# A change to a kernel

A Trainium2 kernel in raw Bass. Each change is traced through the code before it is run; then its result is given, and at the end why.

## The inputs

From the reference program:

~~~python
kernel_name = 'mk_decoder_postln_d2_seqx_r4_49c775'
~~~

The reference program's inputs, by name, type and shape:

~~~text
x: float32 [16, 128, 256]
ctx_1024: float32 [16, 128, 256]
L0_attn_w1_w: float32 [256, 256]
L0_attn_w1_b: float32 [256]
L0_attn_v1_w: float32 [256, 256]
L0_attn_v1_b: float32 [256]
L0_attn_w2_w: float32 [256, 256]
L0_attn_w2_b: float32 [256]
L0_attn_conv_w: float32 [256, 1, 3]
L0_attn_A: float32 [256, 16]
L0_attn_B_ssm: float32 [256, 16]
L0_attn_C_ssm: float32 [256, 16]
L0_attn_D_ssm: float32 [256]
L0_xattn_Wq: float32 [256, 256]
L0_xattn_Wk: float32 [256, 256]
L0_xattn_Wv: float32 [256, 256]
L0_xattn_Wo: float32 [256, 256]
L0_xattn_bo: float32 [256]
L0_ffn_Wr: float32 [256, 16]
L0_ffn_br: float32 [16]
L0_ffn_W1: float32 [16, 256, 1024]
L0_ffn_b1: float32 [16, 1024]
L0_ffn_W2: float32 [16, 1024, 256]
L0_ffn_b2: float32 [16, 256]
L1_attn_ln1_g: float32 [256]
L1_attn_ln1_b: float32 [256]
L1_attn_Wk: float32 [256, 256]
L1_attn_Wv: float32 [256, 256]
L1_attn_Wr: float32 [256, 256]
L1_attn_Wo: float32 [256, 256]
L1_attn_time_decay: float32 [256]
L1_attn_time_first: float32 [256]
L1_attn_mix_k: float32 [256]
L1_attn_mix_v: float32 [256]
L1_attn_mix_r: float32 [256]
L1_attn_ln2_g: float32 [256]
L1_attn_ln2_b: float32 [256]
L1_attn_Wfk: float32 [256, 1024]
L1_attn_Wfv: float32 [1024, 256]
L1_attn_Wfr: float32 [256, 256]
L1_xattn_gamma_x: float32 [256]
L1_xattn_beta_x: float32 [256]
L1_xattn_gamma_l: float32 [256]
L1_xattn_beta_l: float32 [256]
L1_xattn_Wq: float32 [256, 512]
L1_xattn_Wkv: float32 [256, 1024]
L1_xattn_Wo: float32 [512, 256]
L1_ffn_gate_weight: float32 [32, 256]
L1_ffn_gate_bias: float32 [32]
L1_ffn_w_gate: float32 [32, 256, 128]
L1_ffn_w_up: float32 [32, 256, 128]
L1_ffn_w_down: float32 [32, 128, 256]
L1_ffn_shared_w_gate: float32 [256, 128]
L1_ffn_shared_w_up: float32 [256, 128]
L1_ffn_shared_w_down: float32 [128, 256]
L1_ffn_anchor_w_gate: float32 [16, 256, 64]
L1_ffn_anchor_w_up: float32 [16, 256, 64]
L1_ffn_anchor_w_down: float32 [16, 64, 256]
~~~

## The kernel

This version passes the check below. Parts that the changes do not touch are left out, as marked.

~~~python
from collections import deque
from contextlib import ExitStack, contextmanager
import numpy as np
import concourse.bass as bass
from concourse import mybir
ALU = mybir.AluOpType
ACT = mybir.ActivationFunctionType
AX = mybir.AxisListType
F32 = mybir.dt.float32
F16 = mybir.dt.float16
I32 = mybir.dt.int32
U32 = mybir.dt.uint32
NBT = 16
UNITS = ((0, 2), (2, 2), (4, 2), (6, 2), (8, 2), (10, 2), (12, 2), (14, 1), (15, 1))
ROOMS = (0, 1, 2, 0, 1, 2, 0, 1, 2)
FLOOR = 43264
D = 256
EPS = 1e-5
NT0 = 47
NT1 = 127
NTA = 32
LIKELY0 = 41
LIKELY1 = 114
ROW0 = 2048 + 2048 + 8
# ... lines 25 to 30 stand in the diff
          (("k1", 256), ("v1r", 256), ("r1", 256), ("o1", 256), ("fr", 256), ("fk", 1024)),
          (("q2", 512), ("kv2", 1024)),
          (("r0", 16), ("sg", 128), ("su", 128), ("gw", 32)))
WCOLS = {}
WIDTH = []
for _i, _piece in enumerate(PIECES):
    _at = 0
    for _n, _w in _piece:
        WCOLS[_n] = (_i, _at, _w)
        _at += _w
    WIDTH.append(_at)
VEC = ["w1_b", "v1_b", "cw0", "cw1", "cw2", "Dss", "g1", "b1", "td", "tf", "mk", "mv", "mr", "g2", "b2",
       "gx", "bx", "gl", "bl"]
CST = {}
_at = 0
for _n, _w in (("ident", 128), ("tri", 128), ("ones", 128), ("iota", 128), ("iota128", 16), ("tok", 16),
               ("part", 1), ("mask", 2), ("mhalf", 16), ("less", 16), ("later", 16), ("cos", 64), ("sin", 64)):
# ... lines 48 to 50 left out
ROWS = ["w2_b", "bo", "br", "gb"]
class Engine:
    def __init__(self, sem, chained):
        self.q, self.sem, self.n, self.seen, self.chained = [], sem, 0, {}, chained
    def wait(self, *handles):
        for sem, value in handles:
            if self.seen.get(id(sem), 0) < value:
                self.seen[id(sem)] = value
                self.q.append((sem, value))
# ... lines 60 to 69 left out
    def dma(self, fn, out, in_, lane, w=(), **kw):
        self.wait(*w)
        if lane.n:
            self.wait((lane.sem, lane.n))
        lane.n += 16
        self.q.append((fn, (out, in_), kw, lane.sem, 16))
        return (lane.sem, lane.n)
# ... lines 77 to 81 left out
        self.q.append((fn, (out, None, src, bass.IndirectOffsetOnAxis(ap=idx, axis=0)), {}, lane.sem, 16))
        return (lane.sem, lane.n)
    def scatter(self, fn, dst, idx, src, lane, w=()):
        self.wait(*w)
        if lane.n:
            self.wait((lane.sem, lane.n))
        lane.n += 16
        self.q.append((fn, (dst, bass.IndirectOffsetOnAxis(ap=idx, axis=0), src, None), {}, lane.sem, 16))
        return (lane.sem, lane.n)
    def dma_at(self, index, most, size, out, src, lane, w=()):
# ... lines 92 to 95 left out
        def run(eng):
            at = eng.value_load(index, min_val=0, max_val=most)
            eng.dma_start(out, src[bass.ds(at * size, size), :]).then_inc(lane.sem, 16)
        self.q.append((run,))
        return (lane.sem, lane.n)
    def copy_at(self, index, most, size, out, src, w=()):
        self.wait(*w)
        self.n += 1
        def run(eng):
            at = eng.value_load(index, min_val=0, max_val=most)
            eng.tensor_copy(out, src[:, bass.ds(at * size, size)]).then_inc(self.sem, 1)
        self.q.append((run,))
        return (self.sem, self.n)
    def emit(self, eng, q=None):
        for item in self.q if q is None else q:
# ... lines 111 to 114 left out
            elif len(item) == 6:
                count, least, most, body, had, gets = item
                at = eng.value_load(count, min_val=0, max_val=most)
                with eng.If(at > least):
# ... lines 119 to 129 left out
class Lane:
    def __init__(self, sem):
        self.sem, self.n = sem, 0
class Slots:
    def __init__(self, items):
        self.q = deque((i, ()) for i in items)
    def get(self):
        return self.q.popleft()
    def put(self, item, *handles):
        self.q.append((item, handles))
def pipeline(items, every=1):
    live, items, n = [], deque(items), 0
    while items or live:
        if items and n % every == 0:
            live.append(items.popleft())
        live = [g for g in live if next(g, "end") != "end"]
        n += 1
def build(nc, ins, out):
    with ExitStack() as ctx:
        nsem = [0]
        def sem():
            nsem[0] += 1
            return ctx.enter_context(nc.semaphore(f"s{nsem[0]}"))
        T = Engine(sem(), False)
        V = Engine(sem(), True)
        A = Engine(sem(), False)
        G = Engine(sem(), True)
        S = Engine(sem(), False)
        v, a, p, t, s = nc.vector, nc.scalar, nc.gpsimd, nc.tensor, nc.sync
        arena = ctx.enter_context(nc.sbuf_tensor("arena", [128, 53200], F32))
        top, limit = [0], [53200]
        banks = [ctx.enter_context(nc.psum_tensor(f"bank{i}", [128, 512], F32)) for i in range(8)]
        def alloc(n):
            at = top[0]
            top[0] += (n + 15) // 16 * 16
            assert top[0] <= limit[0], top[0]
            return arena[:, at:at + n]
        def view(ap, off, dims, p0=0, p1=128):
            base = ap[p0:p1, off:off + 1]
            return bass.AP(tensor=base.tensor, offset=base.offset, ap=[list(base.ap[0])] + [list(d) for d in dims])
        def barrier():
            marks = [(e.sem, e.n) for e in (T, V, A, G)]
            for e in (T, V, A, G, S):
                e.wait(*marks)
        def mm(o, l, r, start, stop, w=(), sig=False):
            return T(t.matmul, o, l, r, start=start, stop=stop, w=w, sig=sig, skip_group_check=True)
# ... lines 176 to 178 left out
        def where_more(count, least, most, h):
            engines = (T, V, A, G, S)
# ... lines 181 to 191 left out
        X = alloc(16 * D)
        XT = alloc(2 * 2048)
        vec = alloc(2 * len(VEC))
        cst = alloc(NC)
        rows = alloc(D * len(ROWS))
# ... lines 197 to 200 left out
        wsd = alloc(D)
# ... lines 202 to 210 left out
        def wcol(name, kc, c0=0, n=None):
            i, at, width = WCOLS[name]
            n = width if n is None else n
            return W[i][:, kc * WIDTH[i] + at + c0:kc * WIDTH[i] + at + c0 + n]
# ... lines 215 to 217 left out
        def cc(name, i=0, n=None):
            at, width = CST[name]
            return cst[:, at + i:at + i + (width - i if n is None else n)]
        def row(name, dims, n=0):
            return view(rows, D * ROWS.index(name) + n, dims)
        ident = cc("ident")
        xv = ins["x"].rearrange("(g b t) f -> g t b f", g=4, b=4)
        cv = ins["ctx"].rearrange("(g b t) f -> g t b f", g=4, b=4)
        def load_w(i):
            return S.dma(s.dma_start, view(W[i], 0, [[WIDTH[i], 2], [1, WIDTH[i]]]), ins[f"w{i}"].rearrange("(k p) n -> p k n", p=128), Lane(sem()))
        h_abc = S.dma(s.dma_start, abc[:, 0:96], ins["abc"], Lane(sem()))
        h_vec = S.dma(s.dma_start, vec[:, 0:2 * len(VEC)], ins["vec"], Lane(sem()))
        h_cst = S.dma(s.dma_start, cst, ins["cst"], Lane(sem()))
        h_x, h_w = [], [None] * 5
        for g in range(4):
            h_x.append(S.dma(s.dma_start, view(X, g * 1024, [[256, 4], [1, 256]]), xv[g], Lane(sem())))
            if g == 0:
                h_w[0] = load_w(0)
        h_rows = S.dma(s.dma_start, rows, ins["rows"], Lane(sem()))
        for e in (T, V, A, G):
            e.wait(h_cst)
        ps = Slots(range(8))
        def bank(i):
            return banks[i][:, :]
        def layernorm(src, dst, nb, w=(), act=False, again=None):
            st, sw = stats.get()
            V.wait(*w, *sw)
            if act:
                A.wait(*w)
            for b in range(nb):
                V(v.bn_stats, st[:, 6 * b:6 * b + 6], src(b), free=b > 0)
            for b in range(nb):
                V(v.bn_aggr, st[:, 24 + 2 * b:26 + 2 * b], st[:, 6 * b:6 * b + 6], free=b > 0)
            ve = view(st, 25, [[2, nb]])
            h = V(v.tensor_scalar, st[:, 32:32 + nb], ve, EPS, None, ALU.add)
            hp = G(p.tensor_tensor, st[:, 40:40 + nb], st[:, 32:32 + nb], cc("mhalf", 0, nb), ALU.pow, w=[h])
            yield
            V.wait(hp)
            r = st[:, 40:40 + nb]
            if not act:
                for b in range(nb):
                    h = V(v.tensor_scalar, dst(b), src(b), st[:, 24 + 2 * b:25 + 2 * b], st[:, 40 + b:41 + b],
                          ALU.subtract, ALU.mult, free=b > 0)
                stats.put(st, h)
                return h
            h = V(v.scalar_tensor_tensor, st[:, 36:36 + nb], view(st, 24, [[2, nb]]), -1.0, r, ALU.mult, ALU.mult)
            for b in range(nb):
                h = A(a.activation, dst(b), src(b), ACT.Identity, scale=st[:, 40 + b:41 + b], bias=st[:, 36 + b:37 + b], w=[h] if not b else ())
            if again is not None:
                V(v.tensor_tensor, st[:, 44:44 + nb], r, r, ALU.mult)
                hv = V(v.tensor_scalar, st[:, 32:32 + nb], st[:, 44:44 + nb], -EPS, 1.0 + EPS, ALU.mult, ALU.add)
                hp = G(p.tensor_tensor, again, st[:, 32:32 + nb], cc("mhalf", 0, nb), ALU.pow, w=[hv])
                stats.put(st, h, hp)
                return h, hp
            stats.put(st, h)
            return h
        def scaled(src, r, dst, nb, w):
            A.wait(*w)
            for b in range(nb):
                h = A(a.activation, dst(b), src(b), ACT.Copy, scale=r[:, b:b + 1])
            return h
        def to_feature(src, w, nb=4, nk=2):
            got = []
            for kc in range(nk):
                bk, bw = ps.get()
                T.wait(*w, *bw)
                for b in range(nb):
                    h = tr(bank(bk)[:, b * 128:(b + 1) * 128], src(b, kc), ident, sig=(b == nb - 1))
# ... lines 286 to 312 left out
        for m in range(2):
            V(v.tensor_reduce, K[:, 256 * m + 127:256 * m + 255], view(P, 2048 * m, [[1, 128], [128, 16]]), AX.X, ALU.add)
            hk = V(v.tensor_tensor, K[:, 256 * m + 127:256 * m + 128], K[:, 256 * m + 127:256 * m + 128], vcol("Dss", m), ALU.add)
        h_kd = S.dma(s.dma_start, kd.rearrange("(m c) j -> c m j", m=2), view(K, 0, [[256, 2], [1, 256]]), Lane(sem()), w=[hk])
        h_pad = G(p.memset, xcT[:, 4096:4112], 0.0)
        for cb in [convbuf.get() for _ in range(3)]:
            h = G(p.memset, cb[0], 0.0)
# ... lines 320 to 322 left out
        lanes = [Lane(sem()) for _ in range(10)]
        def load_toeplitz(q):
            tb, tw = mP.get()
            got = []
            for m in range(2):
                src = bass.AP(tensor=kd.tensor, offset=(128 * m + 16 * q) * 256 + 64, ap=[[1, 64], [256, 16], [1, 128]])
                got.append(S.dma(s.dma_start, view(tb, 0, [[128, 16], [1, 128]], 64 * m, 64 * m + 64), src, lanes[(2 * q + m) % 10], w=[h_kd, *tw]))
            return tb, got
        toeplitz = deque(load_toeplitz(q) for q in range(5))
        def phase_a(g):
# ... lines 333 to 375 left out
            for half, (bk, _) in enumerate(got):
                for b in range(4):
                    for m, y2, _ in ys:
                        at = b * 128 + 64 - 64 * half
# ... lines 380 to 389 left out
        def state_space(q):
# ... lines 391 to 393 left out
            for i in range(4):
                for half in range(2):
                    for j in range(4):
                        c = 4 * i + j
                        at = (q * 16 + c) * 32 + 16 * half
# ... lines 399 to 426 left out
        h_late = [S.dma(s.dma_start, view(wo2, 0, [[256, 4], [1, 256]]), ins["wo2"].rearrange("(k p) n -> p k n", p=128), Lane(sem())),
                  S.dma(s.dma_start, view(wfv, 0, [[256, 8], [1, 256]]), ins["wfv"].rearrange("(k p) n -> p k n", p=128), Lane(sem())),
                  S.dma(s.dma_start, wsd, ins["wsd"], Lane(sem())),
                  S.dma(s.dma_start, b2r[0:16, :], ins["b2"], Lane(sem()))]
# ... lines 431 to 433 left out
        def phase_b(g):
# ... lines 435 to 438 left out
            xg = X[:, g * 1024:(g + 1) * 1024]
            hb = G(p.tensor_tensor, xg.rearrange("p (b f) -> p b f", b=4), xg.rearrange("p (b f) -> p b f", b=4), row("w2_b", [[0, 4], [1, 256]]), ALU.add, w=[h_rows, h_x[g], h_xt[g]])
            yield
            T.wait(hz)
            for b2 in range(2):
# ... lines 444 to 449 left out
                xx = X[:, g * 1024 + b2 * 512:g * 1024 + b2 * 512 + 512]
# ... lines 451 to 460 left out
        yg = Slots([held[:, i * 256:(i + 1) * 256] for i in range(8)])
        lg, pr, mi, idf, sm1 = (held[:, at:at + n] for at, n in ((0, 256), (256, 256), (512, 128), (640, 32), (672, 64)))
        OH = held[:, 736:992].bitcast(F16)
        xd0 = nc.dram_tensor("xd0", [2048, 256], F32, kind="Internal").ap()
# ... lines 465 to 467 left out
        V(v.memset, none, 0.0, free=True)
        xs1 = nc.dram_tensor("xs1", [(32 * 17 + 1) * 128, ROWX], F32, kind="Internal").ap()
        xsa = nc.dram_tensor("xsa", [(16 * 17 + 1) * 128, ROWX], F32, kind="Internal").ap()
        ys1 = nc.dram_tensor("ys1", [YS + 7 * 2048, 256], F32, kind="Internal").ap()
        fills = deque([(xsa, 2176 * e, 2176) for e in range(16)] + [(xs1, 2176 * e, 2176) for e in range(32)] + [(xsa, 16 * 2176, 128), (xs1, 32 * 2176, 128)])
        ys0 = nc.dram_tensor("ys0", [NT0 * 128, 256], F32, kind="Internal").ap()
        h_tail = S.dma(s.dma_start, ys0[LIKELY0 * 128:, :].rearrange("(p k) f -> p (k f)", p=128), view(none, 0, [[0, NT0 - LIKELY0], [1, 256]]), Lane(sem()), w=[(V.sem, V.n)])
        fl = [Lane(sem()) for _ in range(3)]
        h_fill = []
        def fill_zeros(src, width, w):
            if fills:
                dst, at, n = fills.popleft()
# ... lines 480 to 494 left out
        nlane = Lane(sem())
        h_cn = []
        sel = alloc(576)
        h_sel = S.dma(s.dma_start, sel, ins["sel"], Lane(sem()))
        clane = [Lane(sem()) for _ in range(2)]
# ... lines 500 to 525 left out
        C = [dict() for _ in range(4)]
# ... lines 527 to 531 left out
        def pre_c(g):
            c = C[g]
            cb, hc = c["ctx"]
            xg = xrow(g)
            for kc, bk, h in to_feature(lambda b, kc: xg(b)[:, kc * 128:kc * 128 + 128], [h_x1[g]]):
                hx = A(a.activation, XT[:, kc * 2048 + g * 512:kc * 2048 + g * 512 + 512], bank(bk), ACT.Copy, w=[h])
# ... lines 538 to 549 left out
            T.wait(hx, hct, h_w[1])
# ... lines 551 to 580 left out
        def norm_c(g):
            cb, hc = C[g]["ctx"]
            nb, w = cnb.get()
            V.wait(hc)
# ... lines 585 to 602 left out
        def maxima(g, b):
# ... lines 604 to 607 left out
            hs = [None] * 4
# ... lines 609 to 625 left out
        def powers(g, b, mt, hm):
# ... lines 627 to 629 left out
            hs = [None] * 4
# ... lines 631 to 671 left out
        def logits(c0, nb, name, E, hx, steps=1):
# ... lines 673 to 684 left out
        def choose_c(g):
            h_xd.append(S.dma(s.dma_start, xd0[512 * g:512 * g + 512, :].rearrange("(c p) f -> p c f", p=128), view(X, g * 1024, [[256, 4], [1, 256]]), Lane(sem()), w=[h_x1[g]]))
# ... lines 687 to 708 left out
        def post_c(g):
# ... lines 710 to 712 left out
            for b2 in range(2):
# ... lines 714 to 718 left out
                xx = X[:, g * 1024 + b2 * 512:g * 1024 + b2 * 512 + 512]
# ... lines 720 to 732 left out
        for _ in pre_c(0):
# ... lines 734 to 765 left out
        for _ in post:
            pass
        for _ in post_c(3):
# ... lines 769 to 773 left out
        def route(E, KK, NT, OH, oh_h, keep, spare, big, o):
# ... lines 775 to 809 left out
            hb = V(v.tensor_tensor, ex3, view(bank(b1), 0, [[E, 16], [1, E]]), ex3, ALU.add, w=[h])
# ... lines 811 to 860 left out
        for _ in route(16, 2, NT0, OH, h, alloc, alloc, r["big"], r):
# ... lines 862 to 876 left out
        wl = [Lane(sem()) for _ in range(8)]
        xl = [Lane(sem()) for _ in range(8)]
        yl = [Lane(sem()) for _ in range(3)]
        G.wait(r["h"], *h_xd)
# ... lines 881 to 884 left out
        def tile0(i):
# ... lines 886 to 888 left out
            hx = G.gather(p.indirect_dma_start, xt_, xd0, gidx[:, i:i + 1], xl[i % 5], w=xw)
# ... lines 890 to 894 left out
            T.wait(hx, *bw)
# ... lines 896 to 903 left out
            hb, hbw = hr.get()
            for mg in range(2):
                bk, bw = ps.get()
                T.wait(*bw)
                hs = []
# ... lines 909 to 936 left out
            h = S.dma(s.dma_start, ys0[i * 128:(i + 1) * 128, :], yb, yl[i % 3], w=[h])
# ... lines 938 to 944 left out
        cnl, kvl = [Lane(sem()) for _ in range(2)], [Lane(sem()) for _ in range(2)]
        h_kv, loaded, turning = [], [], []
        def load_cn():
            u = len(loaded)
            if u < 8:
                cb, w = cbuf.get()
                loaded.append((cb, A.dma(a.dma_start, view(cb, 0, [[256, 2], [1, 256]]), cnd[256 * u:256 * u + 256, :].rearrange("(b t) f -> t b f", b=2), cnl[u % 2], w=[*h_cn, *w])))
        def context(u):
            cb, hc = loaded[u]
            ct, cw = cnT.get()
            for kc, bk, h in to_feature(lambda b, kc: cb[:, b * 256 + kc * 128:b * 256 + kc * 128 + 128], [hc], 2):
# ... lines 956 to 960 left out
            for b in range(2):
                ob, ow = kvo.get()
                bk, bw = ps.get()
                T.wait(hl, h_w[3], *h_late, *bw)
# ... lines 965 to 970 left out
                hr_ = G(p.tensor_tensor, rb, rb, ob[:, 0:512], ALU.add, w=[h])
# ... lines 972 to 975 left out
                hv = A(a.activation, ob[:, 512:1024], bank(bk), ACT.Copy, w=[h, *ow])
# ... lines 977 to 986 left out
        def turn_keys():
# ... lines 988 to 990 left out
            for m in range(4):
                h = tr(bank(bk)[:, m * 128:(m + 1) * 128], rb[:, m * 128:(m + 1) * 128], ident, sig=(m == 3))
            rope.put(rb, h)
            hk = A(a.activation, ob[:, 0:512], bank(bk), ACT.Copy, w=[h, hr_])
            ps.put(bk, hk)
            h_kv.append(A.dma(a.dma_start, kvd[128 * n:128 * n + 128, :], ob, kvl[n % 2], w=[hk]))
            kvo.put(ob, h_kv[-1])
        ticks, units = [0], []
        def tick():
# ... lines 1000 to 1002 left out
            units[:] = [c for c in units if next(c, "end") != "end"]
# ... lines 1004 to 1008 left out
        with where_more(counts[0:1, 0:1], LIKELY0, NT0, r["hn"]):
            kept = wl
            wl, xl, yl = ([Lane(sem()) for _ in range(n)] for n in (5, 5, 3))
# ... lines 1012 to 1018 left out
        for e in (T, V, A, G):
            e.wait(*h_ys[-3:])
        G.wait(h_tail, *h_ys)
        barrier()
        cl = [Lane(sem()) for _ in range(8)]
        posi = posi0.bitcast(I32)
        def comb0(u):
            got = {}
            for b in range(2):
                c = 2 * u + b
                for kk in range(2):
                    buf, w = yg.get()
                    got[b, kk] = (buf, G.gather(p.indirect_dma_start, buf, ys0, posi[:, 2 * c + kk:2 * c + kk + 1], cl[4 * (u % 2) + 2 * b + kk], w=w))
            yield
            bk, bw = ps.get()
            T.wait(h_gt, *bw, *h_late)
# ... lines 1035 to 1037 left out
            xx = X[:, u * 512:u * 512 + 512]
            h = V(v.tensor_tensor, xx, bank(bk), xx, ALU.add, w=[h, *h_xd], free=True)
            ps.put(bk, h)
            hx = [h, h]
            for kk in range(2):
                for b in range(2):
                    c = 2 * u + b
                    buf, hb = got[b, kk]
                    hx[b] = V(v.scalar_tensor_tensor, X[:, c * 256:c * 256 + 256], buf, sbc(mx, 8 * c + kk), X[:, c * 256:c * 256 + 256], ALU.mult, ALU.add, w=[hb, hx[b]], free=True)
                    yg.put(buf, hx[b])
            yield
            rows2 = lambda b: X[:, (2 * u + b) * 256:(2 * u + b) * 256 + 256]
            return (yield from layernorm(rows2, rows2, 2, act=True, again=once[:, 2 * u:2 * u + 2]))
# ... lines 1051 to 1064 left out
        for i in range(2):
            kvo.put(XT[:, 2048 + 1024 * i:3072 + 1024 * i])
            rope.put(alloc(512))
        kvo.put(alloc(1024))
        none = alloc(ROWX)
        assert top[0] <= 48848
        V(v.memset, none, 0.0, free=True)
# ... lines 1072 to 1078 left out
        for _ in range(5):
            b, _w = XN.get()
            h = G(p.memset, b, 0.0)
            XN.put(b, h)
        def affine(src, hs, gn, bn):
            xn, xw = XN.get()
            for kc, bk, h in to_feature(src, [hs], 2):
# ... lines 1086 to 1089 left out
        def phase_e(u):
            xg = lambda b: X[:, (2 * u + b) * 256:(2 * u + b) * 256 + 256]
            xx = X[:, u * 512:u * 512 + 512]
            hx, hr2 = yield from comb0(u)
            xb, xw = xnb.get()
            h = scaled(xg, once[:, 2 * u:2 * u + 2], lambda b: xb[:, b * 256:(b + 1) * 256], 2, [hx, hr2, *xw])
            fill_zeros(none, ROWX, (V.sem, V.n))
# ... lines 1097 to 1101 left out
            hd = G(p.tensor_tensor, view(dbuf, 0, [[256, 2], [128, 2], [1, 128]]), view(xn, 1, now), view(xn, 0, now), ALU.subtract, w=[hn, *dw])
# ... lines 1103 to 1111 left out
            fill_zeros(none, ROWX, (V.sem, V.n))
            yield
            T.wait(h_w[2], *h_late)
            wkb, ww = wk.get()
            bks = []
            for (b, h), name in zip(mixed, ("k1", "v1r", "r1")):
# ... lines 1118 to 1148 left out
            fill_zeros(none, ROWX, (T.sem, T.n))
# ... lines 1150 to 1157 left out
            hi_ = V(v.tensor_tensor, xi, bank(bk), xx, ALU.add, w=[h, hx, *w])
# ... lines 1159 to 1161 left out
            h = yield from layernorm(lambda b: xi[:, b * 256:(b + 1) * 256], lambda b: xb[:, b * 256:(b + 1) * 256], 2, w=xw, act=True)
            hxx = G(p.tensor_tensor, xx, xx, xi, ALU.add, w=[hi_])
# ... lines 1164 to 1168 left out
            hs_ = G(p.tensor_tensor, view(hh, 0, [[256, 2], [128, 2], [1, 128]]), view(xn, 1, now), view(xn, 0, now), ALU.add, w=[hn, *w])
            fill_zeros(none, ROWX, (V.sem, V.n))
# ... lines 1171 to 1182 left out
            for m2 in range(4):
# ... lines 1184 to 1191 left out
                hkk = G(p.tensor_tensor, kb[:, m2 * 512:m2 * 512 + 512], rb, rb, ALU.mult, w=[hr_, *kw])
# ... lines 1193 to 1203 left out
            h3 = V(v.scalar_tensor_tensor, xx, t_, 0.5, xx, ALU.mult, ALU.add, w=[hxx])
# ... lines 1205 to 1207 left out
            yield from layernorm(xg, xg, 2, act=True, again=once[:, 2 * u:2 * u + 2])
            yield
        live, todo, n = [], deque(phase_e(u) for u in range(8)), 0
        while todo or live:
            for _ in range(2 if n < 5 else 1):
                tick()
            if todo:
                live.append(todo.popleft())
            live = [e for e in live if next(e, "end") != "end"]
# ... lines 1217 to 1219 left out
        for e in (V, A, G, S):
            e.wait(*h_kv[-2:])
        limit[0] = 53200
        top[0], limit[0] = FLOOR, 53200
        XB = Slots([alloc(6 * ROWX) for _ in range(3)])
        wd = alloc(224)
        h_wd = S.dma(s.dma_start, wd, ins["wd"], Lane(sem()))
        def chooser(nb):
            got = [alloc(n * nb) for n in (32, 32, 32, 4, 16, 16, 4, 8, 8, 6)] + [alloc(96 * nb).bitcast(F16), alloc(8 * nb).bitcast(F16)]
            return got + [alloc(192 * nb), alloc(32), alloc(nb), alloc(32 * nb), alloc(16 * nb), alloc(7 * nb)]
        rooms_at = top[0]
        rooms = [chooser(2) for _ in range(3)]
        assert top[0] - rooms_at >= 2048 + 2 * (NTA + NT1)
        tri16, ones16 = alloc(64).bitcast(F16), alloc(64).bitcast(F16)
        run = alloc(48)
# ... lines 1235 to 1240 stand in the diff
        V(v.tensor_scalar, runa, cc("iota", 0, 16), 2176.0, None, ALU.mult, free=True)
        sl = [Lane(sem()) for _ in range(7)]
        h_s1, h_sa = [], []
        top[0], limit[0] = marks[3], FLOOR
        xnb = Slots([alloc(1024) for _ in range(2)])
        LT = Slots([alloc(1024) for _ in range(2)])
        qT = Slots([alloc(2048) for _ in range(2)])
        kl = Slots([alloc(2048) for _ in range(2)])
        KV = Slots([alloc(1536) for _ in range(5)])
        sb = Slots([alloc(512) for _ in range(4)])
        pt = Slots([alloc(512) for _ in range(4)])
        sm = Slots([alloc(32) for _ in range(5)])
        oT2 = Slots([alloc(512) for _ in range(2)])
        clane2 = [Lane(sem()) for _ in range(5)]
        F = [dict() for _ in range(4)]
        FB = [dict() for _ in range(16)]
        def pre_f(g):
            c = F[g]
            xg = xrow(g)
            xb, xw = xnb.get()
            h = scaled(xg, once[:, 4 * g:4 * g + 4], lambda b: xb[:, b * 256:(b + 1) * 256], 4, xw)
# ... lines 1262 to 1265 left out
            for kc, bk, h in to_feature(lambda b, kc: xb[:, b * 256 + kc * 128:b * 256 + kc * 128 + 128], [h]):
                hl = A(a.activation, lt[:, kc * 512:kc * 512 + 512], bank(bk), ACT.Identity, scale=vcol("gl", kc), bias=vcol("bl", kc), w=[h, *lw])
# ... lines 1268 to 1270 left out
            T.wait(hl, h_w[3], *h_late)
# ... lines 1272 to 1274 left out
            for m in range(4):
# ... lines 1276 to 1279 left out
                c["hq"] = A(a.activation, q[:, m * 512:(m + 1) * 512], bank(bk), ACT.Copy, scale=0.125, w=[h, *qw])
# ... lines 1281 to 1289 left out
        def load_kv():
            n = len(got_kv)
            if n < 16:
                kv, w = KV.get()
                got_kv.append((kv, S.dma(s.dma_start, kv[:, 0:1024], kvd[128 * n:128 * n + 128, :], clane2[n % 5], w=[*h_kv, *w])))
        got_kv = []
        def keys_f(g, b):
# ... lines 1297 to 1305 left out
            c["hv"] = A(a.activation, c["kv"][:, 1024:1536], bank(bk), ACT.Copy, w=[h, c["hkx"]])
# ... lines 1307 to 1311 left out
        def scores_f(k):
# ... lines 1313 to 1319 left out
            hs = [None, None]
            for j in range(2):
                ch = 2 * hf + j
                for src, (key, step, at) in enumerate(keys):
                    for rg in range(2):
                        r64 = slice(64 * rg, 64 * rg + 64)
                        hs[rg] = mm(bank(got[rg][0])[:, j * 256 + src * 128:j * 256 + src * 128 + 128], q[r64, ch * 512 + b * 128:ch * 512 + b * 128 + 128],
                                    key[r64, ch * step + at:ch * step + at + 128], True, True, sig=(j == 1 and src == 1))
            if hf and b == 3:
                qT.put(q, *hs)
                kl.put(f["kl"], *hs)
            d["hs"] = hs
        def powers_f(k):
# ... lines 1333 to 1335 left out
            for rg in range(2):
                bk = d["banks"][rg][0]
                hm = V(v.tensor_reduce, m_[:, 2 * rg:2 * rg + 2], view(bank(bk), 0, [[256, 2], [1, 256]]), AX.X, ALU.max, negate=True, w=[d["hs"][rg], *mw], free=True)
# ... lines 1339 to 1351 left out
        def turn_f(k):
            turned = H[k]["turned"] = []
            for e, hn in H[k]["es"]:
                bk, bw = ps.get()
                T.wait(hn, *bw)
                for i in range(4):
                    h = tr(bank(bk)[:, i * 128:(i + 1) * 128], e[:, i * 128:(i + 1) * 128], ident, sig=(i == 3))
                sb.put(e, h)
                b2, bw = pt.get()
                h = A(a.activation, b2, bank(bk), ACT.Copy, w=[h, *bw])
                ps.put(bk, h)
                turned.append((b2, h))
        def values_f(k):
# ... lines 1365 to 1380 left out
            if hf:
                KV.put(c["kv"], h)
                c["ot"], tw = oT2.get()
                c["hot"] = A(a.activation, c["ot"], bank(bk), ACT.Copy, w=[h, *tw])
                ps.put(bk, c["hot"])
        ranked, scored, placed = {}, {}, {}
        def choose_f(u, c0, nb, hx):
# ... lines 1388 to 1391 left out
            bk, h = yield from logits(c0, nb, "gw", 32, hx, 2)
# ... lines 1393 to 1409 left out
            V(v.tensor_reduce, gmask[:, 0:n4], view(cmp_, 0, [[4, n4], [1, 4]]), AX.X, ALU.add)
# ... lines 1411 to 1433 left out
            for at, lhs in ((0, tri16), (192, ones16)):
                for kk in range(6):
                    mm(bank(bk)[:, at:at + 32 * nb], lhs, view(OH6h, kk * 32, [[192, nb], [1, 32]]), kk == 0, kk == 5)
                h = mm(bank(bk)[:, at + 128:at + 128 + 16 * nb], lhs, OHA[:, 0:16 * nb], True, True, sig=(at > 0))
# ... lines 1438 to 1440 left out
            t3, w1, w2 = view(wd, 14 * c0, [[14, nb], [2, 6]]), twn[:, 0:nb], twn[:, 16:16 + nb]
            scored[u] = V(v.tensor_reduce, t3, b4, AX.X, ALU.add, w=[h_wd])
            V(v.tensor_reduce, w1, t3, AX.X, ALU.add)
# ... lines 1444 to 1449 left out
            for c in range(nb):
                V(v.tensor_tensor, at1[:, 32 * c:32 * c + 32], bank(bk)[:, 32 * c:32 * c + 32], run1, ALU.add)
                V(v.tensor_tensor, ata[:, 16 * c:16 * c + 16], bank(bk)[:, 128 + 16 * c:144 + 16 * c], runa, ALU.add, free=True)
                V(v.tensor_tensor, run1, bank(bk)[:, 192 + 32 * c:224 + 32 * c], run1, ALU.add)
# ... lines 1454 to 1457 left out
            V(v.tensor_reduce, pk[:, 0:n6], view(big6, 0, [[32, n6], [1, 32]]), AX.X, ALU.add)
            V(v.tensor_reduce, pk[:, n6:7 * nb], view(ata, 0, [[16, nb], [1, 16]]), AX.X, ALU.add, free=True)
            hp = V(v.tensor_copy, pki.bitcast(I32)[:, 7 * c0:7 * c0 + 7 * nb], pk[:, 0:7 * nb])
            yield
            placing.append(place(c0, nb, hx, hp, placed[u]))
            if u < len(UNITS) - 1:
                yield from placing[-1]
        placing = []
        def place(c0, nb, hx, hp, ht):
            at = pki.bitcast(I32)[:, 7 * c0:7 * c0 + 7 * nb]
            if not c0:
                G.wait(*h_fill)
            xg = X[:, 256 * c0:256 * (c0 + nb)]
            def anchor_rows():
                b, w = XB.get()
                A(a.activation, view(b, 0, [[ROWX, nb], [1, 256]]), view(xg, 0, [[256, nb], [1, 256]]), ACT.Copy, w=[hx, *w])
                return b, A(a.activation, view(b, 256, [[ROWX, nb], [1, 2]]), view(wd, 14 * c0 + 12, [[14, nb], [1, 2]]), ACT.Copy, w=[h_wd])
            def rows_of(c):
# ... lines 1476 to 1481 stand in the diff
            h_sa.extend(hs)
            XB.put(b, *hs)
            nxt = rows_of(0)
            yield
            for c in range(nb):
                b, hc = nxt
                hs = []
                for kk in range(6):
                    hs.append(G.scatter(p.indirect_dma_start, xs1, at[:, 6 * c + kk:6 * c + kk + 1], b[:, ROWX * kk:ROWX * kk + ROWX], sl[kk], w=[hc, hp]))
                    if kk == 5:
                        h_s1.extend(hs)
                        XB.put(b, *hs)
                        if c + 1 < nb:
# ... lines 1495 to 1500 stand in the diff
            for name in ("sg", "su"):
                bk, bw = ps.get()
                T.wait(*bw)
                for kc in range(2):
                    h = mm(bank(bk), wcol(name, kc), XT[:, kc * 2048 + g * 512:kc * 2048 + g * 512 + 512], kc == 0, kc == 1, sig=(kc == 1))
                bks.append(bk)
            s_ = XT[:, g * 512:g * 512 + 512]
            h = A(a.activation, s_, bank(bks[0]), ACT.Silu, w=[h])
            yield
            h_sh[g] = V(v.tensor_tensor, s_, bank(bks[1]), s_, ALU.mult, w=[h], free=True)
            ps.put(bks[0], h_sh[g])
            ps.put(bks[1], h_sh[g])
            yield
        def post_f(g, b):
            c = FB[4 * g + b]
            xg = xrow(g)(b)
# ... lines 1517 to 1522 left out
            h = V(v.tensor_tensor, xg, bank(bk)[:, 0:256], xg, ALU.add, w=[h])
            ps.put(bk, h)
            yield
            h = yield from layernorm(lambda _b: xg, lambda _b: xg, 1)
            yield
            for u, (c0, nb) in enumerate(UNITS):
                if c0 + nb == 4 * g + b + 1:
                    yield from choose_f(u, c0, nb, h)
                    yield
        for _ in range(2):
            load_kv()
        sides = []
        def side(*more):
            sides.extend(more)
            sides[:] = [i for i in sides if next(i, "end") != "end"]
        side(pre_f(0))
        for _ in range(2):
            side()
        side(keys_f(0, 0))
        for _ in range(5):
# ... lines 1543 to 1563 left out
        WB = arena[:, marks[4]:marks[4] + 32 * ROW1]
        h_wb, r1 = [], {}
        def load_experts():
            i = len(h_wb)
            h_wb.append(S.dma(s.dma_start, view(WB, 4 * i * ROW1, [[ROW1, 4], [1, ROW1]]), ins["bank1"][512 * i:512 * (i + 1), :].rearrange("(e p) n -> p e n", p=128), Lane(sem())))
        def early():
            yield
            S.wait((T.sem, T.n), (V.sem, V.n), (A.sem, A.n), (G.sem, G.n))
# ... lines 1572 to 1574 left out
        for _ in range(5):
# ... lines 1576 to 1578 left out
        while sides:
            side()
        for _ in placing[-1]:
# ... lines 1582 to 1585 left out
        old = arena[:, wo2_at:wo2_at + 3072]
        aring = Slots([old[:, i * ROWA:(i + 1) * ROWA] for i in range(6)] + [spare])
        yr = Slots([alloc(256) for _ in range(4)])
        xb, xw = XB.get()
        xring = Slots([])
        for i in range(6):
            xring.put(xb[:, i * ROWX:(i + 1) * ROWX], *xw)
        wbufs = [alloc(ROW1) for _ in range(3)]
        aring.put(wbufs[2][:, 0:ROWA])
# ... lines 1595 to 1597 left out
        twd = arena[:, rooms_at + 2048:rooms_at + 2048 + 2 * (NTA + NT1)]
        def tables(E, NT, run, o):
            cnt, t16, ti, te = alloc(E), sh1[:, 0:16 * E], alloc(E), alloc(E)
            o["exp"], o["blk"] = alloc(NT), alloc(NT)
            V(v.scalar_tensor_tensor, cnt, cc("iota", 0, E), -2176.0, run, ALU.mult, ALU.add)
            V(v.tensor_tensor, view(t16, 0, [[16, E], [1, 16]]), view(cnt, 0, [[1, E], [0, 16]]), view(cc("iota128"), 0, [[0, E], [1, 16]]), ALU.is_gt)
            V(v.tensor_reduce, ti, view(t16, 0, [[16, E], [1, 16]]), AX.X, ALU.add)
            h = V(v.tensor_tensor_scan, te, cc("ones", 0, E), ti, 0.0, ALU.mult, ALU.add)
            o["hn"] = V(v.tensor_copy, counts[:, 1:2], te[:, E - 1:E])
            yield
            bk, bw = ps.get()
            T.wait(h, *bw)
            tr(bank(bk)[0:E, 0:128], te, ident)
            h = tr(bank(bk)[0:E, 128:256], ti, ident, sig=True)
            tT, cmp_ = sh2[0:E, 0:256], sh2[0:E, 256:256 + NT]
            h = V(v.tensor_copy, tT, bank(bk)[0:E, 0:256], w=[h])
            ps.put(bk, h)
            h = V(v.tensor_scalar, cmp_, cc("iota", 0, NT)[0:E, :], tT[:, 0:1], None, ALU.is_ge)
            yield
            bk, bw = ps.get()
            T.wait(h, *bw)
            mm(bank(bk)[:, 0:NT], cc("ones")[0:E, :], cmp_, True, True)
            h = mm(bank(bk)[:, 128:128 + NT], tT[:, 128:256], cmp_, True, True, sig=True)
            j = sh3[:, 0:NT]
            V(v.tensor_tensor, j, cc("iota", 0, NT), bank(bk)[:, 128:128 + NT], ALU.subtract, w=[h])
            V(v.tensor_scalar, o["exp"].bitcast(I32), bank(bk)[:, 0:NT], float(E - 1), None, ALU.min, free=True)
            h = V(v.scalar_tensor_tensor, j, bank(bk)[:, 0:NT], 17.0, j, ALU.mult, ALU.add)
            ps.put(bk, h)
            o["h"] = V(v.tensor_scalar, o["blk"].bitcast(I32), j, 17.0 * E, None, ALU.min)
            yield
        sh1, sh2, sh3 = arena[:, rooms_at + 1024:rooms_at + 1536], arena[:, rooms_at + 1536:rooms_at + 1920], arena[:, rooms_at + 1920:rooms_at + 2048]
        ra = {}
        h_y = []
        xl1, yl1 = [Lane(sem()) for _ in range(6)], [Lane(sem()) for _ in range(4)]
        def scale_row(n, xt_, hx):
            tw = twd[:, 2 * n:2 * n + 2]
            V(v.tensor_copy, tw[:, 0:1], xt_[:, 256:257], w=[hx], free=True)
            return tw, V(v.scalar_tensor_tensor, tw.bitcast(I32)[:, 1:2], cc("part"), 128.0 * n, xt_[:, 257:258], ALU.add, ALU.max, free=True)
        def send(n, tw, yb, h, hd):
            h = G.scatter(p.indirect_dma_start, ys1, tw.bitcast(I32)[:, 1:2], yb, yl1[n % 4], w=[h, hd])
            yr.put(yb, h)
            h_y.append(h)
        def anchors(i):
# ... lines 1641 to 1643 left out
            for n in two:
                xt_, xw = xring.get()
                xs.append((xt_, S.dma_at(blks[0:1, n:n + 1], 17 * 16, 128, xt_[:, 0:ROWX], xsa, xl1[n % 6], w=[ra["h"], *xw])))
            yield
            ws = []
            for n in two:
                wt, ww = aring.get()
                E = S if n % 4 == 3 else A
                ws.append((wt, E.dma_at(exps[0:1, n:n + 1], 15, 128, wt[:, 0:ROWA], ins["banka"], wl[n % 8], w=[ra["h"], *ww])))
# ... lines 1653 to 1655 left out
            for k, (xt_, hx) in enumerate(xs):
                T.wait(hx)
                for j in range(2):
                    h = tr(bank(bk)[:, k * 256 + j * 128:k * 256 + (j + 1) * 128], xt_[:, j * 128:(j + 1) * 128], ident, sig=(j == 1))
            tws = []
            for n, (xt_, hx) in zip(two, xs):
                tws.append(scale_row(n, xt_, hx))
# ... lines 1663 to 1676 left out
            hb, hbw = hr.get()
            h = A(a.activation, hb[:, 0:128], bank(bk)[:, 0:128], ACT.Silu, w=[h, *hbw])
            yield
            h = V(v.tensor_tensor, hb[:, 0:128], bank(bk)[:, 128:256], hb[:, 0:128], ALU.mult, w=[h], free=True)
# ... lines 1681 to 1684 left out
            hs = [mm(bank(got[k][0])[:, 0:256], hb[64 * k:64 * k + 64, 0:128], wt[64 * k:64 * k + 64, 256:512], True, True, sig=True) for k, (wt, _) in enumerate(ws)]
            for k, (wt, _) in enumerate(ws):
                aring.put(wt, hs[k])
            hr.put(hb, *hs)
            for k, n in enumerate(two):
                tw, hd = tws[k]
                yb, yw = yr.get()
                if k:
                    h = V(v.tensor_scalar, yb, bank(got[k][0])[:, 0:256], tw[:, 0:1], None, ALU.mult, w=[hs[k], hd, *yw], free=True)
                else:
                    h = A(a.activation, yb, bank(got[k][0])[:, 0:256], ACT.Copy, scale=tw[:, 0:1], w=[hs[k], hd, *yw])
                ps.put(got[k][0], h)
                send(n, tw, yb, h, hd)
            yield
        def tile1(i, n):
# ... lines 1700 to 1705 stand in the diff
            T.wait(hx, *bw)
            for j in range(2):
                h = tr(bank(bk)[:, j * 128:(j + 1) * 128], xt_[:, j * 128:(j + 1) * 128], ident, sig=(j == 1))
            tw, hd = scale_row(n, xt_, hx)
            xring.put(xt_, h, hd)
            xt2, xw = xtr.get()
            h = A(a.activation, xt2, bank(bk)[:, 0:256], ACT.Copy, w=[h, *xw])
            ps.put(bk, h)
            yield
            wt, ww = wring.get()
            hw = V.copy_at(exps[0:1, i:i + 1], 31, ROW1, wt, WB, w=[*ww, *h_wb])
            yield
            bk, bw = ps.get()
# ... lines 1719 to 1721 left out
                    h = mm(bank(bk)[:, u * 128:(u + 1) * 128], wt[:, (2 * u + j) * 128:(2 * u + j) * 128 + 128], xt2[:, j * 128:(j + 1) * 128], j == 0, j == 1, sig=(u == 1 and j == 1))
            xtr.put(xt2, h)
            hb, hbw = hr.get()
            h = A(a.activation, hb, bank(bk)[:, 0:128], ACT.Silu, w=[h, *hbw])
            yield
            h = V(v.tensor_tensor, hb, bank(bk)[:, 128:256], hb, ALU.mult, w=[h], free=True)
            ps.put(bk, h)
            yield
            bk, bw = ps.get()
            h = mm(bank(bk)[:, 0:256], hb, wt[:, 512:768], True, True, w=[h, *bw], sig=True)
            wring.put(wt, h)
            hr.put(hb, h)
            yb, yw = yr.get()
# ... lines 1735 to 1745 stand in the diff
        V.wait(r1["h"])
        wring = Slots([])
        for _ in range(2):
            n4, w = xt4.get()
            wring.put(wbufs[n4], *w)
        wring.put(wbufs[2], *[h for _, w in aring.q for h in w])
# ... lines 1752 to 1757 stand in the diff
            xl1, yl1 = [Lane(sem()) for _ in range(6)], [Lane(sem()) for _ in range(4)]
            pipeline([tile1(i, NTA + i) for i in range(LIKELY1, NT1)])
# ... lines 1760 to 1794 stand in the diff
            yield
        pipeline([comb1(c) for c in range(16)])
        S.wait(*h_out)
        block = ctx.enter_context(nc.Block())
        @block.sync
        def _(e):
            S.emit(e)
        @block.tensor
        def _(e):
            T.emit(e)
        @block.vector
        def _(e):
            V.emit(e)
# ... lines 1808 to 1811 left out
        def _(e):
            G.emit(e)
def constants():
    c = np.zeros((128, NC), np.float32)
    def put(name, val):
        at, w = CST[name]
        c[:, at:at + w] = val
    r = np.arange(128)
    put("ident", np.eye(128))
# ... lines 1821 to 1823 left out
    put("iota128", 128.0 * np.arange(16)[None, :])
    put("tok", r[:, None] + 128.0 * np.arange(16)[None, :])
    put("part", r[:, None])
    even = (r // 16) % 2 == 0
    put("mask", np.stack([even, ~even], 1) / 16.0)
    put("mhalf", -0.5)
    put("less", (np.arange(4)[None, :] < np.arange(4)[:, None]).reshape(1, 16))
    put("later", (np.arange(16) > 0)[None, :])
    inv = (1.0 / np.float32(10000.0) ** (np.arange(0, 64, 2, dtype=np.float32) / np.float32(64))).astype(np.float32)
    th = (r.astype(np.float32)[:, None] * inv[None, :]).astype(np.float32)
    put("cos", np.concatenate([np.cos(th), np.cos(th)], 1))
    put("sin", np.concatenate([-np.sin(th), np.sin(th)], 1))
    return c
def destinations():
# ... lines 1838 to 1844 stand in the diff
    lines = (r[:, None] % 32 == np.arange(4)[None, :])[:, :, None].repeat(128, 2).reshape(128, 512)
    halves = np.broadcast_to(np.arange(32)[None, :] < 16, (128, 32))
    return np.concatenate([lines, halves, ~halves], 1).astype(np.float32)
def kernel(**inputs):
    import concourse.bacc as bacc
    from concourse.bass_utils import run_bass_kernel_spmd as run
    I = {k: np.asarray(x) for k, x in inputs.items()}
    cat = lambda xs: np.ascontiguousarray(np.concatenate(xs, 1))
    pieces = [
        [I["L0_attn_w1_w"].T, I["L0_attn_v1_w"].T, I["L0_attn_w2_w"].T],
        [I["L0_xattn_Wq"].T, I["L0_xattn_Wk"].T, I["L0_xattn_Wv"].T, I["L0_xattn_Wo"].T],
        [I["L1_attn_Wk"], I["L1_attn_Wv"], I["L1_attn_Wr"], I["L1_attn_Wo"], I["L1_attn_Wfr"], I["L1_attn_Wfk"]],
        [I["L1_xattn_Wq"], I["L1_xattn_Wkv"]],
# ... lines 1858 to 1866 left out
    rows = np.zeros((len(ROWS), 256), np.float32)
    for i, n in enumerate(("L0_attn_w2_b", "L0_xattn_bo", "L0_ffn_br", "L1_ffn_gate_bias")):
        rows[i, :I[n].shape[0]] = I[n]
    rows = np.ascontiguousarray(np.broadcast_to(rows.reshape(1, -1), (128, rows.size)))
    chunks = lambda x, n: x.reshape(x.shape[0], n, 128, -1).transpose(0, 2, 1, 3).reshape(x.shape[0] * 128, -1)
    bank0 = cat([chunks(I["L0_ffn_W1"], 2), chunks(I["L0_ffn_W2"], 8), chunks(I["L0_ffn_b1"], 8)])
    bank1 = cat([chunks(I["L1_ffn_w_gate"], 2), chunks(I["L1_ffn_w_up"], 2), I["L1_ffn_w_down"].reshape(4096, 256)])
    down = np.zeros((16, 128, 256), np.float32)
    down[:, 0:64] = down[:, 64:128] = I["L1_ffn_anchor_w_down"]
    banka = cat([chunks(I["L1_ffn_anchor_w_gate"], 2), chunks(I["L1_ffn_anchor_w_up"], 2), down.reshape(2048, 256)])
    arrays = {"x": I["x"].reshape(2048, 256), "ctx": I["ctx_1024"].reshape(2048, 256), **{f"w{i}": cat(p) for i, p in enumerate(pieces)}, "vec": vec, "abc": abc,
              "rows": rows, "cst": constants(), "wo2": I["L1_xattn_Wo"], "wfv": I["L1_attn_Wfv"],
              "wsd": I["L1_ffn_shared_w_down"], "b2": I["L0_ffn_b2"], "bank0": bank0, "bank1": bank1, "banka": banka, "sel": selectors(), "wd": destinations()}
    arrays = {k: np.ascontiguousarray(x) for k, x in arrays.items()}
    nc = bacc.Bacc("TRN2", target_bir_lowering=False, num_devices=1)
    ins = {k: nc.dram_tensor(f"in_{k}", x.shape, mybir.dt.from_np(x.dtype), kind="ExternalInput").ap() for k, x in arrays.items()}
    out = nc.dram_tensor("out_x", (2048, 256), F32, kind="ExternalOutput").ap()
    build(nc, ins, out)
    r = run(nc, [{f"in_{k}": x for k, x in arrays.items()}], core_ids=[0])
    return r.results[0]["out_x"].reshape(16, 128, 256)
~~~

## The check

Each version is built for the chip and then run in the instruction-level simulator with its race detector on. The run must end, and the outputs must be finite and agree with the reference within bounds. A version can fail by a data race, a semaphore race, a deadlock, NaN or inf, wrong values, a read of memory that it has not written, or a refusal by the build. The simulator fills memory that was never written with NaN and refuses most reads of bytes that still belong to an earlier tile.

## Change 1, to the kernel above

~~~diff
--- before.py
+++ after.py
@@ -25,6 +25,7 @@
 ROW1 = 256 + 256 + 256
 ROWX = 258
 YS = 128 * (NT1 + NTA)
+YA = YS + 6 * 2048
 ROWA = 128 + 128 + 256
 PIECES = ((("w1", 256), ("v1", 256), ("w2", 256)),
           (("q0", 256), ("k0", 256), ("v0", 256), ("o0", 256)),
@@ -1235,6 +1236,8 @@
         run1, runa = run[:, 0:32], run[:, 32:48]
         pki = alloc(4 * 28)
         spare = alloc(ROWA)
+        XA = Slots([alloc(ROWX) for _ in range(2)])
+        late = []
         V(v.tensor_copy, tri16, cc("tri"))
         V(v.tensor_copy, ones16, cc("ones"), free=True)
         V(v.tensor_scalar, run1, cc("iota", 0, 32), 2176.0, None, ALU.mult, free=True)
@@ -1476,6 +1479,14 @@
                 b, w = XB.get()
                 A(a.activation, view(b, 0, [[ROWX, 6], [1, 256]]), view(xg, 256 * c, [[0, 6], [1, 256]]), ACT.Copy, w=[hx, *w])
                 return b, A(a.activation, view(b, 256, [[ROWX, 6], [1, 2]]), view(wd, 14 * (c0 + c), [[2, 6], [1, 2]]), ACT.Copy, w=[ht])
+            if nb == 1:
+                b, w = XA.get()
+                A(a.activation, b[:, 0:256], xg, ACT.Copy, w=[hx, *w])
+                hc = A(a.activation, b[:, 256:258], wd[:, 14 * c0 + 12:14 * c0 + 14], ACT.Copy, w=[h_wd])
+                yield
+                h_sa.append(G.scatter(p.indirect_dma_start, xsa, at[:, 6:7], b, sl[6], w=[hc, hp]))
+                late.append((at, rows_of))
+                return
             b, hc = anchor_rows()
             yield
             hs = [G.scatter(p.indirect_dma_start, xsa, at[:, 6 * nb + c:6 * nb + c + 1], b[:, ROWX * c:ROWX * c + ROWX], sl[c], w=[hc, hp]) for c in range(nb)]
@@ -1495,6 +1506,14 @@
                             nxt = rows_of(c + 1)
                     if kk % 2:
                         yield
+        def late_rows():
+            for at, rows_of in late:
+                b, hc = rows_of(0)
+                yield
+                hs = [G.scatter(p.indirect_dma_start, xs1, at[:, kk:kk + 1], b[:, ROWX * kk:ROWX * kk + ROWX], sl[kk], w=[hc]) for kk in range(6)]
+                h_s1.extend(hs)
+                XB.put(b, *hs)
+                yield
         h_sh = {}
         def shared(g):
             bks = []
@@ -1700,6 +1719,11 @@
             exps, blks = r1["exp"].bitcast(I32), r1["blk"].bitcast(I32)
             xt_, xw = xring.get()
             hx = S.dma_at(blks[0:1, i:i + 1], 17 * 32, 128, xt_[:, 0:ROWX], xs1, xl1[n % 6], w=[r1["h"], *xw])
+            part = i // 12 if i % 12 == 8 and i < 96 else -1
+            if part >= 0:
+                ab, w = back.get()
+                rows = ys1[YA + 256 * part:YA + 256 * (part + 1), :].rearrange("(c p) f -> p c f", p=128)
+                hb_ = S.dma(s.dma_start, view(ab, 0, [[256, 2], [1, 256]]), rows, bl[part % 4], w=[*w, *h_y[0:NTA]])
             yield
             yield
             bk, bw = ps.get()
@@ -1735,11 +1759,19 @@
             h = A(a.activation, yb, bank(bk)[:, 0:256], ACT.Copy, scale=tw[:, 0:1], w=[h, hd, *yw])
             ps.put(bk, h)
             send(n, tw, yb, h, hd)
+            if part >= 0:
+                xp = X[:, 512 * part:512 * part + 512]
+                back.put(ab, G(p.tensor_tensor, xp, xp, ab, ALU.add, w=[hb_]))
             yield
         for _ in tables(16, NTA, runa, ra):
             pass
         S.wait(*h_sa)
-        items = [tables(32, NT1, run1, r1)]
+        def both(*gens):
+            live = list(gens)
+            while live:
+                live = [i for i in live if next(i, "end") != "end"]
+                yield
+        items = [both(tables(32, NT1, run1, r1), late_rows())]
         pipeline(items + [anchors(i) for i in range(NTA // 2)])
         assert len(h_sh) == 4 and len(h_wb) == 8
         S.wait(*h_s1)
@@ -1752,6 +1784,11 @@
         for b, w in (XB.get(), XB.get()):
             for i in range(2):
                 wring.put(b[:, i * ROW1:(i + 1) * ROW1], *w)
+        back = Slots([])
+        for i in range(6):
+            back.put(old[:, i * ROWA:(i + 1) * ROWA], *[h for _, w in aring.q for h in w])
+        bl = [Lane(sem()) for _ in range(4)]
+        G.wait((A.sem, A.n))
         pipeline([tile1(i, NTA + i) for i in range(LIKELY1)])
         known = len(h_y)
         with where_more(counts[0:1, 1:2], LIKELY1, NT1, r1["hn"]):
@@ -1760,35 +1797,47 @@
             V.wait(*h_y[known:])
             V(v.memset, r1["exp"][:, 0:1], 0.0)
         del h_y[known:]
+        sums = []
+        for c in range(16):
+            if c % 2 == 0:
+                bk, bw = ps.get()
+                T.wait(*bw)
+            T.wait(h_sh[c // 4], *h_late)
+            sums.append(bank(bk)[:, 256 * (c % 2):256 * (c % 2) + 256])
+            mm(sums[c], XT[:, c * 128:(c + 1) * 128], wsd, True, False)
         barrier()
         S.wait(*h_y)
         S.wait((V.sem, V.n))
-        yg = Slots([WB[:, i * 1792:(i + 1) * 1792] for i in range(6)])
+        yg = Slots([WB[:, i * 1536:(i + 1) * 1536] for i in range(8)])
         acc = Slots([xtr.get()[0] for i in range(3)])
-        cl = [Lane(sem()) for _ in range(6)]
+        cl = [Lane(sem()) for _ in range(8)]
         ol = [Lane(sem()) for _ in range(3)]
         h_out = []
         def comb1(c):
             b, w = yg.get()
-            hb = S.dma(s.dma_start, b, ys1[YS + 896 * c:YS + 896 * (c + 1), :].rearrange("(p k) f -> p (k f)", k=7), cl[c % 6], w=w)
+            hb = S.dma(s.dma_start, b, ys1[YS + 768 * c:YS + 768 * (c + 1), :].rearrange("(p k) f -> p (k f)", k=6), cl[c % 8], w=w)
+            yield
             yield
             yield
             yield
             yield
             xx = X[:, c * 256:(c + 1) * 256]
-            ht = G(p.tensor_tensor, b[:, 1536:1792], b[:, 1280:1536], b[:, 1536:1792], ALU.add, w=[hb])
-            bk, bw = ps.get()
-            T.wait(hb, h_sh[c // 4], *h_late, *bw)
-            mm(bank(bk)[:, 0:256], ident, xx, True, False)
-            mm(bank(bk)[:, 0:256], XT[:, c * 128:(c + 1) * 128], wsd, False, False)
-            for kk in range(5):
-                h = mm(bank(bk)[:, 0:256], ident, b[:, 256 * kk:256 * (kk + 1)], False, kk == 4, sig=(kk == 4))
-            yield
-            hx = V(v.tensor_tensor, xx, bank(bk)[:, 0:256], b[:, 1536:1792], ALU.add, w=[h, ht], free=True)
-            ps.put(bk, hx)
+            ht = G(p.tensor_tensor, b[:, 1280:1536], b[:, 1024:1280], b[:, 1280:1536], ALU.add, w=[hb])
+            yield
+            T.wait(hb)
+            for kk in range(4):
+                h = mm(sums[c], ident, b[:, 256 * kk:256 * (kk + 1)], False, kk == 3, sig=(kk == 3))
+            yield
+            V(v.tensor_tensor, xx, xx, b[:, 1280:1536], ALU.add, w=[ht])
+            hx = V(v.tensor_tensor, xx, sums[c], xx, ALU.add, w=[h])
             yg.put(b, hx)
+            steps = layernorm(lambda _: xx, lambda _: ac, 1, w=[hx], act=True)
+            next(steps)
+            yield
+            yield
             ac, aw = acc.get()
-            h = yield from layernorm(lambda b: xx, lambda b: ac, 1, w=[hx, *aw])
+            A.wait(*aw)
+            h = yield from steps
             h = S.dma(s.dma_start, out[c * 128:(c + 1) * 128, :], ac, ol[c % 3], w=[h])
             acc.put(ac, h)
             h_out.append(h)
@@ -1838,7 +1887,8 @@
     r = np.arange(128)
     wd = np.zeros((128, 16, 7, 2), np.float32)
     wd[:, :, 6, 0] = 0.1
-    wd[:, :, :, 1] = YS + 896 * np.arange(16)[None, :, None] + 7 * r[:, None, None] + np.arange(7)[None, None, :]
+    wd[:, :, :, 1] = YS + 768 * np.arange(16)[None, :, None] + 6 * r[:, None, None] + np.arange(7)[None, None, :]
+    wd[:, :, 6, 1] = YA + 128 * np.arange(16)[None, :] + r[:, None]
     return wd.reshape(128, 224)
 def selectors():
     r = np.arange(128)
~~~

### Trace

1. The diff, hunk by hunk.
   - `YA = YS + 6 * 2048` is a new row base in DRAM `ys1`.
   - `XA`, two SBUF slots of 258 columns, and the list `late` are added.
   - `place` gains an `nb == 1` branch: an anchor row into `XA`, a scatter on `sl[6]`, and the six-way rows deferred.
   - `late_rows` issues the deferred scatters into `xs1` on `sl[0..5]`.
   - `tile1` loads anchor results from `ys1` into `back` on lanes `bl` and adds them into `X` on G.
   - `both` runs `tables(32, ...)` and `late_rows` together.
   - `back`, `bl` and a G wait on A are set up.
   - `sums` opens 16 accumulations in 8 PSUM banks before the barrier.
   - `comb1` uses `yg` 8 x 1536, eight `cl` lanes, `sums[c]`, and a split layernorm with `act=True`.
   - `destinations` uses stride 768 with 6 per token, and anchors at `YA`.

2. Rows of `ys1`. Token p of chunk c, choice k, goes to `YS + 768c + 6p + k`; the largest is YS + 11520 + 762 + 5 = YS + 12287. `YA` starts at YS + 12288, and its last row is YS + 14335, inside YS + 7*2048. The broadcast shapes are (128,16,7), and (128,16) for the overwritten entry 6. `comb1` reads 768 rows as `(p k)` with k=6, giving 1536 columns. The indices agree.

3. Space in the FLOOR region, in columns. `XB` 3*1552 = 4656, `wd` 224, three choosers of 1088 = 3264, two 64s, run 48, `pki` 112, `spare` 512: 8944. `XA` adds 2*272 = 544, so 9488 of 9936 (224 bytes short of 2 KiB spare). It fits.

4. Does `place` run out of slots? Only units 7 and 8 have `nb == 1`, so `XA` is taken twice and has two slots. `at[:, 6:7]` is column 6*nb for nb=1. The scatter waits `hc, hp`, and `h_sa` is complete before `S.wait(*h_sa)`. `XB` has three slots; one goes to `xring`, and `late_rows` takes and returns the others in turn. Its scatters wait `hc` only, but G already waited each `hp` for the anchor scatter of the same unit. `S.wait(*h_s1)` comes after the pipeline that runs `late_rows`, so `tile1` sees those rows. These places close.

5. Is the anchor read back before it is written? `i % 12 == 8 and i < 96` gives i = 8, 20, ..., 92 and part 0 to 7. `rows` covers 256 rows, two chunks, and lands in the 512 columns of a `ROWA` slot. The DMA waits `h_y[0:NTA]`, the 32 sends of `anchors`, which all precede the `tile1` sends. The chunk pair 2*part, 2*part+1 matches `X[:, 512*part:...]`. The last part is 92, below LIKELY1 = 114, so none of it falls in the conditional section.

6. Does G overwrite `X` under a reader? `late_rows` reads `X` on A, and `G.wait((A.sem, A.n))` precedes the tiles. `back` reuses the `aring` memory with every handle in `aring.q`, all of which are back by then. Closed by those two lines.

7. The early `sums`. Eight `ps.get()` calls take all eight banks, and `comb1` asks for none. The waits on handles from inside `where_more` depend on lines left out there; no finding rests on them. The trips are:
   - c=0: bank a, columns 0:256, `mm(sums[0], ..., True, False)`.
   - c=1: same bank a, columns 256:512, `mm(sums[1], ..., True, False)`.
   - c=14 and 15: the eighth bank, likewise.

   What does the second start do to the first group, which is still open? The Trainium skill's PSUM page states that a first matmul clears the written bits of the whole 2 KiB bank on the quadrants it writes, and sets only its own columns. Each output has 128 partitions, so all four quadrants are cleared. After c=1, columns 0:256 hold the shared-expert product with clear bits; columns 256:512 have set bits.

8. Follow to `comb1(0)`. `for kk in range(4): h = mm(sums[c], ident, b[...], False, kk == 3, ...)`. At kk=0 the start flag is False and the bits of columns 0:256 are clear, so the matmul overwrites: the shared product `XT @ wsd` is gone. Then kk=1 to 3 add to choice 0. For c=1 the bits are set, and all four add to the shared product. A middle trip, c=8 and c=9, repeats this: 8 loses and 9 keeps. For c=15 the sum is right; for c=14 it is lost. Does anything restore it? `V(v.tensor_tensor, xx, xx, b[:, 1280:1536], ALU.add...)` adds choices 4 and 5 only, and `X` carries the residual and anchor. No later line adds the shared expert. Eight of the sixteen chunks go into the last layernorm without it.

9. Other PSUM question: V reads `sums[0]` one tick after T wrote it, while T for c=1 writes the other half of the same bank, waiting only on `T.wait(hb)`. Neither is ordered against the other. The same PSUM page makes two engines in one bank and quadrant a collision even at disjoint columns. Whether they meet in time depends on when the second load lands, so this is possible, while step 8 holds on every schedule.

10. The rest of `comb1`. A slot of `yg` is taken at tick 0 and returned at tick 7, with older generators stepped first, so eight slots suffice. `8*1536 = 12288` columns fit in WB's 24576. `ac` is bound before `steps` resumes, because the lambda is called only after the yield. `A.wait(*aw)` guards the output slot. GpSimd touches only SBUF here. Nothing further.

11. Weighing. The loss of the shared product in even chunks is certain and finite: no NaN follows, because the overwritten columns receive real data. The unordered bank sharing of step 9 is the second candidate and would be reported as a race if the accesses meet. The forecast is that the run ends and the even chunks of 128 tokens disagree with the reference.

Verdict before the run: it gives wrong values (chance of passing: 8 in 100).

### Result

The version failed with a data race.

~~~text
PsumBankConflict: PSUM bank conflict (core 0): PE WRITE(bank1) and the earlier DVE READ(bank1) both use PSUM bank 1, partitions 0-31, and nothing orders them: the earlier instruction is DVE instruction #2383 and engine PE is only synchronized with DVE instructions through #2381.
Prior Instruction I-19750 : DVE TensorTensor wait:S[s2]>=2466 out=[dt.float32@arena_set:[[53200, 128], [1, 256]]] in=[dt.float32@bank1_set:[[512, 128], [1, 256]], dt.float32@arena_set:[[53200, 128], [1, 256]]] op=AluOpType.add  update:S[s2]++1
Current Instruction I-12948 :  PE Matmult wait:S[s136]>=16 out=[dt.float32@bank1_set+256:[[512, 128], [1, 256]]] in=[dt.float32@arena_set+16144:[[53200, 128], [1, 256]], dt.float32@arena_set+8240:[[53200, 128], [1, 128]]] start_tensor_calc=False stop_tensor_calc=False tile_size=(128, 128) tile_position=(0, 0) 
~~~

## Trying a fix

Step 9 found it: PE's write to bank1+256 waits only for its load, S[s136]>=16, and is ordered through DVE #2381, not the bank1 read #2383. The odd chunk must wait for the even chunk's add. The shared bank's second start, step 8, needs mending too.

~~~diff
--- before.py
+++ after.py
@@ -1798,5 +1798,5 @@
             V(v.memset, r1["exp"][:, 0:1], 0.0)
         del h_y[known:]
-        sums = []
+        sums, added = [], []
         for c in range(16):
             if c % 2 == 0:
@@ -1805,5 +1805,5 @@
             T.wait(h_sh[c // 4], *h_late)
             sums.append(bank(bk)[:, 256 * (c % 2):256 * (c % 2) + 256])
-            mm(sums[c], XT[:, c * 128:(c + 1) * 128], wsd, True, False)
+            mm(sums[c], XT[:, c * 128:(c + 1) * 128], wsd, c % 2 == 0, False)
         barrier()
         S.wait(*h_y)
@@ -1825,5 +1825,5 @@
             ht = G(p.tensor_tensor, b[:, 1280:1536], b[:, 1024:1280], b[:, 1280:1536], ALU.add, w=[hb])
             yield
-            T.wait(hb)
+            T.wait(hb, *added[c - c % 2:c])
             for kk in range(4):
                 h = mm(sums[c], ident, b[:, 256 * kk:256 * (kk + 1)], False, kk == 3, sig=(kk == 3))
@@ -1831,4 +1831,5 @@
             V(v.tensor_tensor, xx, xx, b[:, 1280:1536], ALU.add, w=[ht])
             hx = V(v.tensor_tensor, xx, sums[c], xx, ALU.add, w=[h])
+            added.append(hx)
             yg.put(b, hx)
             steps = layernorm(lambda _: xx, lambda _: ac, 1, w=[hx], act=True)
~~~

The pipeline steps older generators first, so chunk c's add is queued before chunk c+1's matmuls and the new wait cannot form a cycle. An even chunk's start clears the bank, so the odd product overwrites clear columns and both halves then accumulate. No space or slot count changes. The remaining risk is a fault in the other new parts that the early stop hid, such as the value of the final sums. Chance of passing: 88 in 100.

The patched version passed the check.

The pass confirms that PE's write and DVE's read in one bank are now ordered, and that with one start per bank the outputs agree with the reference; the patched version was not run on a chip. This is a cure: the early sums stay, and the odd chunk's four matmuls now wait for the even chunk's add. The start edit and the wait were not tested apart. No printed place needs the same mending.

## Why change 1 failed

The deciding rule is on the Trainium skill's PSUM page: two engines may not use one bank and quadrant unordered, even at disjoint columns. Before the change each `comb1` took a bank of its own with `ps.get()`, waited `*bw` on PE, and gave it back by `ps.put(bk, hx)` after DVE's read, so no other chunk could write there unordered.

The same page gives the second rule: a start clears the written bits of the whole bank on its quadrants, so two groups open at once in one bank and quadrant may have only one start, the first issued there.

A chip is exposed too: by that page colliding accesses raise an error and readers mostly get wrong data, whenever the two meet in time.

The trace in hindsight. Step 9 named the right pair and step 11 ranked it wrongly. "Whether they meet in time depends on when the second load lands" is true of a chip, but step 11's "if the accesses meet" is false of the checker, which needs only the missing order, which the printed `T.wait(hb)` showed on every schedule. The run therefore stopped there, before outputs could be compared.

Step 8's loss of the shared product in even chunks follows from the PSUM page's bank-wide clearing of written bits, and would harm a chip. No run showed its numbers, and the patched version removed it together with the race.

Step 3's spare is wrong: 9936 − 9488 is 448 columns, 1792 bytes, which is 256 short of 2 KiB, not 224. The fit still holds.

To carry over. When a change packs two accumulations into halves of one PSUM bank, check that each PE write to one half is ordered, before or after, against the other engine's accesses to the other half in the same quadrants, and that no second start clears a group still open. A missing order there fails this checker, even if the accesses may not meet in time.
